# A change to a kernel

A Trainium2 kernel in raw Bass for eight cores. Each change is traced through the code before it is run; then its result is given, and at the end why.

## The inputs

From the reference program:

~~~python
kernel_name = 'mk_dlrm_tower_d1_rec_r8_9b49f5'
~~~

The reference program's inputs, by name, type and shape, before any split over the cores:

~~~text
dense_ctx: float32 [1024, 16]
ids: int32 [1024, 39]
tbl_0: float32 [1250, 16]
tbl_1: float32 [12500, 16]
tbl_2: float32 [1250, 16]
tbl_3: float32 [125000, 16]
tbl_4: float32 [12500, 16]
tbl_5: float32 [1000, 16]
tbl_6: float32 [12500, 16]
tbl_7: float32 [125000, 16]
tbl_8: float32 [1250, 16]
tbl_9: float32 [125000, 16]
tbl_10: float32 [1000, 16]
tbl_11: float32 [12500, 16]
tbl_12: float32 [1000, 16]
tbl_13: float32 [1250, 16]
tbl_14: float32 [125000, 16]
tbl_15: float32 [1250, 16]
tbl_16: float32 [12500, 16]
tbl_17: float32 [1000, 16]
tbl_18: float32 [125000, 16]
tbl_19: float32 [1250, 16]
tbl_20: float32 [1000, 16]
tbl_21: float32 [125000, 16]
tbl_22: float32 [125000, 16]
tbl_23: float32 [1000, 16]
tbl_24: float32 [125000, 16]
tbl_25: float32 [1000, 16]
tbl_26: float32 [12500, 16]
tbl_27: float32 [125000, 16]
tbl_28: float32 [125000, 16]
tbl_29: float32 [1000, 16]
tbl_30: float32 [12500, 16]
tbl_31: float32 [125000, 16]
tbl_32: float32 [1000, 16]
tbl_33: float32 [125000, 16]
tbl_34: float32 [12500, 16]
tbl_35: float32 [125000, 16]
tbl_36: float32 [12500, 16]
tbl_37: float32 [125000, 16]
tbl_38: float32 [1000, 16]
W_top1: float32 [400, 512]
b_top1: float32 [512]
W_top2: float32 [512, 256]
b_top2: float32 [256]
W_top3: float32 [256, 1]
L0_rec_f0: float32 [1521, 128]
L0_rec_f1: float32 [4992, 128]
L0_rec_f2: float32 [4992, 128]
~~~

## The kernel

This version passes the check below. Parts that the changes do not touch are left out, as marked.

~~~python
from contextlib import ExitStack
import concourse.bass as bass
from concourse import mybir
ALU = mybir.AluOpType
ACT = mybir.ActivationFunctionType
AX = mybir.AxisListType
F32 = mybir.dt.float32
F32R = mybir.dt.float32r
I32 = mybir.dt.int32
CORES = 8
BATCH = 1024
ROWS = BATCH // CORES
P = 128
F = 39
D = 16
M = 128
CR = P // D
CHUNKS = ROWS // CR
BLOCKS = [[0], [1]] + [[c, c + 1] for c in range(2, CHUNKS - 2, 2)] + [[CHUNKS - 2], [CHUNKS - 1]]
NB = len(BLOCKS)
WIDEST = 2 * P
HID1, HID2 = 512, 256
H1T, H2T = HID1 // P, HID2 // P
SH = 3
L0 = 7
XP = F + 1
KR = SH * XP
COPIES = -(-(KR + SH * (L0 - 1)) // F)
PARTS = ((0, 3), (3, 6), (6, 7))
NP = len(PARTS)
FIELDS_AT_ONCE = {1: 13, 2: 8}
GATHERS = [-(-F // FIELDS_AT_ONCE[len(b)]) for b in BLOCKS]
GATHERS_BEFORE = 15
GATHERS_IN = [4, 3, 5, 5, 5, 5, 0, 0, 0, 0]
assert GATHERS_BEFORE + sum(GATHERS_IN) == sum(GATHERS) and len(GATHERS_IN) == NB
GATHER0 = [sum(GATHERS[:b]) for b in range(NB)]
ONCHIP = 2
IDS_FIRST = GATHER0[ONCHIP]
FG = FIELDS_AT_ONCE[1]
FU = 4
GROUPS = -(-F // FU)
UNITS = [(b, c, g) for b in range(NB) for g in range(GROUPS) for c in BLOCKS[b]]
UNIT0 = [sum(GROUPS * len(x) for x in BLOCKS[:b]) for b in range(NB)]
UR = 5
PR = 8
AR = 2
W1_PIECES = [(0, 8), (8, 16), (16, 24), (24, 32), (32, 36), (36, F)]
HALF = P // 2
HR = CR // 2
WARM_FIRST, WARM_SECOND, WARM_NEXT, WARM_LAST = 10, 1, 1, 2
W1_BY_POOL = {12: (4, 5)}
LATE_FROM, LATE_AT_ONCE = 5, 3
def fields_of(g):
    return min(FU, F - FU * g)
ALONE = {0: (1, 3, 5, 6, 8), 1: (1, 3, 5, 7, 9), CHUNKS - 2: (3, 5, 7, 8, 9), CHUNKS - 1: (3, 5, 7, 8)}
def on_vector(c, g):
    if g == 0:
        return False
    if c in ALONE:
        return g in ALONE[c]
    return c % 2 == 0
VECTOR = [u for u in UNITS if on_vector(*u[1:])]
VECTOR_OF = {c: [u for u in VECTOR if u[1] == c] for c in range(CHUNKS)}
SUMMED = [c for c in range(CHUNKS) if VECTOR_OF[c]]
SEEDS = [u for u in UNITS if u[1] in SUMMED and u[2] == 0]
POOLED = [u for u in UNITS if u not in VECTOR and u not in SEEDS]
POOLED_OF = {c: [u for u in POOLED if u[1] == c] for c in range(CHUNKS)}
BY_POOL = [c for c in range(CHUNKS) if POOLED_OF[c]]
LAST = CHUNKS - 1
MIXED = [c for c in BY_POOL if c in SUMMED]
JOINED = [c for c in MIXED if c < 2]
FOLDED = [c for c in BY_POOL if c not in MIXED or c in JOINED]
BY_VECTOR = [c for c in SUMMED if c not in JOINED]
MERGE_GROUPS = (4,)
MERGED = {(b, c, g): (b, c, g + 1) for b in range(2, NB) for c in BLOCKS[b][1:] for g in MERGE_GROUPS}
SUMMANDS_OF = {c: [u for u in POOLED_OF[c] if u not in MERGED and u != UNITS[-1]] for c in range(CHUNKS)}
ADDED = [u for u in POOLED if u in SUMMANDS_OF[u[1]][1:]]
def weighed(u, fields=None):
    at = VECTOR.index(u)
    return sum(fields_of(v[2]) for v in VECTOR[:at]) + (fields_of(u[2]) if fields is None else fields)
def additions(u):
    mine = SUMMANDS_OF[u[1]]
    return ADDED.index(mine[1] if u == mine[0] else u) + 1
def merges(b):
    return [u for u in MERGED if u[0] == b]
def width(b):
    return P * len(BLOCKS[b])
def row0(b):
    return CR * BLOCKS[b][0]
def gather_rows(b, i):
    at = FIELDS_AT_ONCE[len(BLOCKS[b])]
    return min(at, F - at * i) * CR * len(BLOCKS[b])
PE_TURN, PE_G, PE_L0 = 1, 9.5, (5, 6, 8)
DVE_Z, DVE_M0, DVE_SUMS = (0, 0.5, 1.5), 8, 8.5
POOL_JOIN = 0
ACT_COLS, ACT_M0, ACT_G = 1, 7.5, (9.5, 9.5)
FIRST_TURN, FIRST_ROT, FIRST_M0, FIRST_DIAG = 1, 3, (8, 8), 6
FIRST_SPREAD, FIRST_COLS = 0, 1
FIRST_Z, FIRST_L0 = (3, 3, 4), (6, 7, 8)
W1_AFTER = {1: (2,), 4: (3,)}
ACT_DIAG, MERGE_LATER = 6.5, 3
def place(b, tenths):
    return int(tenths * len(BLOCKS[b]) * GROUPS / 10)
def parts_at(b, tenths, first):
    return [t if b == 0 else place(b, t) for t in (first if b == 0 else tenths)]
def cin_tower(nc, a, out):
    with ExitStack() as ctx:
        def sb(name, shape, dt=F32):
            return ctx.enter_context(nc.sbuf_tensor(name, shape, dt))
        def ps(name, shape):
            return ctx.enter_context(nc.psum_tensor(name, shape, F32))
        def sem(name):
            return ctx.enter_context(nc.semaphore(name))
        w0 = sb("w0", [P, L0, M])
# ... lines 115 to 123 left out
        ident = sb("ident", [P, P])
# ... lines 125 to 130 left out
        field_sel = sb("field_sel", [P, P // CR])
        e_x = sb("e_x", [P, F // FG, P])
        x_wrap = sb("x_wrap", [P, 4 * F])
        x_base = sb("x_base", [P, KR])
        base_sb = sb("base_sb", [P, P])
# ... lines 136 to 139 left out
        x_cols = sb("x_cols", [P, CHUNKS, F])
        prod = sb("prod", [P, PR, FU, M])
        acc_p = sb("acc_p", [P, AR, FU, M])
        half = sb("half", [P, 2, M])
# ... lines 144 to 149 left out
        h1 = sb("h1", [P, H1T, ROWS])
        h2 = sb("h2", [P, H2T, ROWS])
        y = sb("y", [1, ROWS])
        w1_in = g2[:, 0:F]
        w0_swapped = prod[:, 0:2].rearrange("p a f m -> p (a f) m")[:, 0:L0]
        u_ps = ps("u_ps", [P, UR, FU * M])
        m0_ps = ps("m0_ps", [P, 512])
        g_ps = [ps("g_ps_low", [P, 512]), ps("g_ps_high", [P, 512])]
        x_dram = {b: nc.dram_tensor(f"x_block{b}", (COPIES * F, CR * len(BLOCKS[b]), D), F32, kind="Internal").ap()
                  for b in range(ONCHIP, NB)}
        s_ids_first = sem("s_ids_first")
        s_ids = sem("s_ids")
        s_at_row = sem("s_at_row")
        s_ident = sem("s_ident")
        s_sel = sem("s_sel")
        s_e_x = sem("s_e_x")
        s_wrap = sem("s_wrap")
        s_rot = sem("s_rot")
        s_base_sb = sem("s_base_sb")
        s_gather = [sem(f"s_gather{col}") for col in range(sum(GATHERS))]
# ... lines 170 to 172 left out
        s_w0_in = sem("s_w0_in")
        s_masks = sem("s_masks")
        s_w1_in = [sem(f"s_w1_in{p}") for p in range(len(W1_PIECES))]
        s_w0 = sem("s_w0")
# ... lines 177 to 181 left out
        s_cols = sem("s_cols")
        s_z = sem("s_z")
# ... lines 184 to 186 left out
        s_sums0 = sem("s_sums0")
        s_u = sem("s_u")
# ... lines 189 to 213 left out
        LATE = [*((w2[:, lo:hi], a["w2"][:, lo:hi]) for lo, hi in W1_PIECES),
                (wt1[:], a["wt1"]), (wt1_ctx[:], a["wt1_ctx"]), (wt2[:], a["wt2"]),
                (wt3[:], a["wt3"]), (bt1[:], a["bt1"]), (bt2[:], a["bt2"]), (ctx_t[:], a["ctx"])]
        assert len(LATE) <= LATE_AT_ONCE * (NB - LATE_FROM)
        def load_w1(eng, p):
            lo, hi = W1_PIECES[p]
            half = (lo + hi + 1) // 2
            eng.dma_start(w1_in[:, lo:half], a["w1"][:, lo:half]).then_inc(s_w1_in[p], 16)
            eng.dma_start(w1_in[:, half:hi], a["w1"][:, half:hi]).then_inc(s_w1_in[p], 16)
        def load_w0(eng, dst, src):
            half = L0 // 2
            eng.dma_start(dst[0:KR, 0:half], src[:, 0:half]).then_inc(s_w0_in, 16)
            eng.dma_start(dst[0:KR, half:L0], src[:, half:L0]).then_inc(s_w0_in, 16)
        def h1_bank(m):
            return (u_ps[:, (len(UNITS) - UR + m) % UR] if m else m0_ps)[:, 0:ROWS]
        base_ps = m0_ps[:, 2 * P:3 * P]
        def rotated(k0, k1):
            j, at = (0, k0) if k1 <= 3 else (1, k0 - 3)
            return g_ps[j][:, P * at:P * (at + k1 - k0)].rearrange("p (k n) -> p k n", n=P)
        def wait_m1(eng, c):
            if c in BY_VECTOR:
                eng.wait_ge(s_sum, BY_VECTOR.index(c) + 1)
            else:
                eng.wait_ge(s_fold, FOLDED.index(c) + 1)
# ... lines 238 to 247 left out
        def _(sp):
            def store_x(b):
                rows, at = CR * len(BLOCKS[b]), FIELDS_AT_ONCE[len(BLOCKS[b])]
                for i in range(GATHERS[b]):
                    n, col = gather_rows(b, i), GATHER0[b] + i
                    sp.wait_ge(s_gather[col], 16)
                    sp.dma_start(bass.AP(x_dram[b].tensor, at * i * rows * D, [[D, n], [F * rows * D, COPIES], [1, D]]),
                                 emb[0:n, col, :].unsqueeze(1).broadcast_to([n, COPIES, D])).then_inc(s_stored[b], 16)
            def load_x(b):
                sp.wait_ge(s_stored[b], 16 * GATHERS[b])
                if b >= ONCHIP + 2:
                    sp.wait_ge(s_z, NP * (b - 1))
                    sp.wait_ge(s_turned, b - 1)
                n, slot = width(b), b % 2
                k1 = PARTS[0][1]
                for k, done in ((range(0, k1), s_x[b]), (None, s_x[b]), (range(k1, L0), s_x_rest[b])):
                    if k is None:
                        sp.dma_start(x_rot[0:KR, slot, L0, 0:n],
                                     bass.AP(x_dram[b].tensor, 0, [[0, SH], [n, XP], [1, n]])).then_inc(done, 16)
                    else:
                        sp.dma_start(x_rot[0:KR, slot, k.start:k.stop, 0:n],
                                     bass.AP(x_dram[b].tensor, SH * n * k.start, [[n, KR], [SH * n, len(k)], [1, n]]))\
                            .then_inc(done, 16)
            sp.dma_start(ids[:, :, 0:IDS_FIRST], a["ids"][:, :, 0:IDS_FIRST]).then_inc(s_ids_first, 16)
            sp.dma_start(ident[:], a["ident"]).then_inc(s_ident, 16)
            sp.dma_start(mask[:], a["mask"]).then_inc(s_masks, 16)
            sp.dma_start(ids[:, :, IDS_FIRST:], a["ids"][:, :, IDS_FIRST:]).then_inc(s_ids, 16)
            store_x(ONCHIP)
            for b in range(ONCHIP, NB):
                load_x(b)
                if b >= LATE_FROM:
                    for dst, src in LATE[LATE_AT_ONCE * (b - LATE_FROM):LATE_AT_ONCE * (b - LATE_FROM + 1)]:
                        sp.dma_start(dst, src).then_inc(s_late, 16)
                if b + 1 < NB:
                    store_x(b + 1)
            sp.wait_ge(s_y, 1)
            sp.dma_start(out, y[:]).then_inc(s_out, 16)
            sp.wait_ge(s_out, 16)
        @block.gpsimd
        def _(pool):
            def gather(b, i):
                n, col = gather_rows(b, i), GATHER0[b] + i
                nc.gpsimd.indirect_dma_start(
                    emb[0:n, col, :], None, a["tables"],
                    bass.IndirectOffsetOnAxis(ap=at_row[0:n, col:col + 1], axis=0)).then_inc(s_gather[col], 16)
            def add(u):
                b, c, g = u
                n, nth = fields_of(g), SUMMANDS_OF[c].index(u)
                place_in = BY_POOL.index(c)
                slot = place_in % AR
                pool.wait_ge(s_prod, POOLED.index(u) + 1)
                for merged in (v for v in MERGED if MERGED[v] == u):
                    pool.wait_ge(s_merged, list(MERGED).index(merged) + 1)
                if nth == 1:
                    if place_in >= AR:
                        old = BY_POOL[place_in - AR]
                        if old in FOLDED:
                            pool.wait_ge(s_half, FOLDED.index(old) + 1)
                        else:
                            pool.wait_ge(s_join, MIXED.index(old) + 1)
                    before = prod[:, POOLED.index(SUMMANDS_OF[c][0]) % PR, 0:n]
                else:
                    pool.wait_ge(s_add, additions(SUMMANDS_OF[c][nth - 1]))
                    before = acc_p[:, slot, 0:n]
                nc.gpsimd.tensor_tensor(acc_p[:, slot, 0:n], before, prod[:, POOLED.index(u) % PR, 0:n], ALU.add)\
                    .then_inc(s_add, 1)
            def fold(c):
                nth, slot = FOLDED.index(c), BY_POOL.index(c) % AR
                pool.wait_ge(s_add, additions(SUMMANDS_OF[c][-1]))
                if c in JOINED:
                    pool.wait_ge(s_acc, weighed(VECTOR_OF[c][-1]))
                    nc.gpsimd.tensor_tensor(acc_p[:, slot], acc_p[:, slot], acc_v[:, SUMMED.index(c) % AR], ALU.add)\
                        .then_inc(s_join, 1)
                    pool.wait_ge(s_join, MIXED.index(c) + 1)
                if nth > 0:
                    pool.wait_ge(s_fold, nth)
                nc.gpsimd.tensor_tensor(half[:], acc_p[:, slot, 0:2], acc_p[:, slot, 2:4], ALU.add).then_inc(s_half, 1)
                pool.wait_ge(s_half, nth + 1)
                nc.gpsimd.tensor_tensor(m1[:, c], half[:, 0], half[:, 1], ALU.add).then_inc(s_fold, 1)
            def w1_low(p):
                lo, hi = W1_PIECES[p]
                pool.wait_ge(s_w1_hi, p + 1)
                nc.gpsimd.tensor_tensor(w1_lo[:, lo:hi], w1_in[:, lo:hi], w1_hi[:, lo:hi].bitcast(F32),
                                        ALU.subtract).then_inc(s_w1_lo[p], 1)
# ... lines 332 to 342 left out
                gather(*todo.pop(0))
                for p in W1_BY_POOL.get(n, ()):
                    w1_low(p)
            for b in range(NB):
                mine = [u for u in POOLED if u[0] == b]
                for n, u in enumerate(mine):
                    if u in ADDED:
                        add(u)
                    share = GATHERS_IN[b]
                    for _ in range(share * (n + 1) // len(mine) - share * n // len(mine)):
                        gather(*todo.pop(0))
                    if u[1] in FOLDED and u[1] not in JOINED and u == POOLED_OF[u[1]][-1]:
                        fold(u[1])
                    if b > 0 and n == POOL_JOIN:
                        for c in BLOCKS[b - 1]:
                            if c in JOINED:
                                fold(c)
            assert not todo
        @block.scalar
        def _(act):
            def copy(dst, src, **kw):
                return nc.scalar.activation(dst, src, ACT.Copy, **kw)
            def move_cols(b):
                n, c0 = len(BLOCKS[b]), BLOCKS[b][0]
                act.wait_ge(s_turned, b + 1)
                if b < ONCHIP:
                    act.wait_ge(s_wrap, 2 * b + 1)
                copy(x_cols[:, c0:c0 + n, :], m0_ps[:, 0:F * n].rearrange("p (c f) -> p c f", f=F)).then_inc(s_cols, 1)
            def copy_base(b):
                act.wait_ge(s_rot, 3 * b + 1)
                if b > 0:
                    act.wait_ge(s_z, NP * b)
                copy(base_sb[0:KR], base_ps[0:KR]).then_inc(s_base_sb, 1)
            def m0_high(b):
                act.wait_ge(s_l0, b + 1)
                if b >= 2:
                    act.wait_ge(s_u, UNIT0[b - 1])
                copy(m0_hi[:, b % 2, 0:width(b)], m0_ps[:, 0:width(b)]).then_inc(s_m0_hi, 1)
            def move_g(b, j):
                n = len(BLOCKS[b])
                act.wait_ge(s_g, 2 * b + j + 1)
                to = g2[:, :, row0(b):row0(b) + CR * n].rearrange("p f (c j r) -> p c j f r", j=2, r=HR)[:, :, j]
                copy(to, g_ps[j][:, 0:n * (F + 1) * HR].rearrange("p (c f r) -> p c f r", c=n, r=HR))\
                    .then_inc(s_g2, 1)
            def diagonal(b):
                cs = slice(BLOCKS[b][0], BLOCKS[b][-1] + 1)
                act.wait_ge(s_cols, b + 1)
                for r in range(HR):
                    copy(x_diag[:, cs, 0:F, r], x_cols[:, cs, :], scale=mask[:, r:r + 1]).then_inc(s_diag, 1)
            def weigh(u):
                b, c, g = u
                i = UNITS.index(u)
                act.wait_ge(s_cols, b + 1)
                if u in SEEDS:
                    nth = SEEDS.index(u)
                    to, done = acc_v[:, nth % AR], s_seed
                    if nth >= AR:
                        old = SUMMED[nth - AR]
                        if old in JOINED:
                            act.wait_ge(s_join, MIXED.index(old) + 1)
                        else:
                            act.wait_ge(s_sum, BY_VECTOR.index(old) + 1)
                else:
                    nth = POOLED.index(u)
                    to, done = prod[:, nth % PR], s_prod
                    if nth >= PR:
                        if POOLED[nth - PR] in MERGED:
                            act.wait_ge(s_merged, list(MERGED).index(POOLED[nth - PR]) + 1)
                        else:
                            act.wait_ge(s_add, additions(POOLED[nth - PR]))
                act.wait_ge(s_u, i + 1)
                for f in range(fields_of(g)):
                    last = copy(to[:, f], u_ps[:, i % UR, M * f:M * (f + 1)],
                                scale=x_cols[:, c, FU * g + f:FU * g + f + 1])
                last.then_inc(done, 1)
            def w1_high(p):
                lo, hi = W1_PIECES[p]
                act.wait_ge(s_w1_in[p], 32)
                copy(w1_hi[:, lo:hi], w1_in[:, lo:hi]).then_inc(s_w1_hi, 1)
            act.wait_ge(s_ids_first, 16)
            load_w0(act, w0, a["w0"])
            load_w1(act, 0)
            load_w0(act, w0_swapped, a["w0_swapped"])
            for p in range(1, len(W1_PIECES)):
                load_w1(act, p)
            w1_high(0)
            move_cols(0)
            copy_base(0)
            w1_high(1)
            m0_high(0)
            w1_high(2)
            w1_high(3)
            act.wait_ge(s_masks, 16)
            for b in range(NB):
                for n, u in enumerate(x for x in UNITS if x[0] == b):
                    if b + 1 < NB:
                        if n == place(b, ACT_COLS):
                            move_cols(b + 1)
                        if b == 0 and n == FIRST_ROT:
                            copy_base(1)
                        if n == (place(b, ACT_M0) if b > 0 else FIRST_M0[0]):
                            m0_high(b + 1)
                    if n == (FIRST_DIAG if b == 0 else place(b, ACT_DIAG) if b + 1 < NB else 0):
                        diagonal(b)
                    for j in range(2):
                        if 0 < b < NB - 2 and n == place(b, ACT_G[j]):
                            move_g(b - 1, j)
                    if u not in VECTOR:
                        weigh(u)
                    if b == 0 and n == 1:
                        w1_high(4)
                        w1_high(5)
            for b in range(NB - 3, NB):
                for j in range(2):
                    move_g(b, j)
            act.wait_ge(s_late, 16 * len(LATE))
            for m in range(1, H1T, 2):
                act.wait_ge(s_h1_ps, m + 1)
# ... lines 461 to 464 left out
        def _(dve):
            def products(b, p):
                k0, k1 = PARTS[p]
                n, w = KR, width(b)
                if b < ONCHIP:
                    if p < 2:
                        dve.wait_ge(s_rot, 3 * b + p + 2)
                    if p == 0:
                        dve.wait_ge(s_base_sb, b + 1)
                    shifted, base = rotated(k0, k1)[0:n], base_sb[0:n].unsqueeze(1)
                else:
                    if p == 0:
                        dve.wait_ge(s_x[b], 32)
                    if p == 1:
                        dve.wait_ge(s_x_rest[b], 16)
                    shifted, base = x_rot[0:n, b % 2, k0:k1, 0:w], x_rot[0:n, b % 2, L0:L0 + 1, 0:w]
                if b > 0:
                    dve.wait_ge(s_l0, b)
                nc.vector.tensor_tensor(z[0:n, k0:k1, 0:w], shifted, base.broadcast_to([n, k1 - k0, w]), ALU.mult)\
                    .then_inc(s_z, 1)
            def selectors():
                dve.wait_ge(s_ident, 16)
                nc.vector.tensor_reduce(row_sel[:], ident[:].rearrange("p (f r) -> p r f", r=CR), AX.X, ALU.add)\
                    .then_inc(s_sel, 1)
                nc.vector.tensor_reduce(field_sel[:], ident[:].rearrange("p (f r) -> p f r", r=CR), AX.X, ALU.add)\
                    .then_inc(s_sel, 1)
            def spread_rows(b, i):
                n, col = gather_rows(b, i), GATHER0[b] + i
                dve.wait_ge(s_gather[col], 16)
                dve.wait_ge(s_sel, 2)
                if b > 0:
                    dve.wait_ge(s_turned, b)
                nc.vector.tensor_tensor(e_x[0:n, i].rearrange("p (r d) -> p r d", d=D),
                                        emb[0:n, col].unsqueeze(1).broadcast_to([n, CR, D]),
                                        row_sel[0:n].unsqueeze(2).broadcast_to([n, CR, D]), ALU.mult).then_inc(s_e_x, 1)
            def wrap_cols(b):
                dve.wait_ge(s_turned, b + 1)
                if b > 0:
                    dve.wait_ge(s_rot, 3 * b)
                nc.vector.tensor_copy(x_wrap[:].rearrange("p (w f) -> p w f", f=F),
                                      m0_ps[:, 0:F].unsqueeze(1).broadcast_to([P, 4, F])).then_inc(s_wrap, 1)
                dve.wait_ge(s_wrap, 2 * b + 1)
                nc.vector.tensor_copy(x_base[:].rearrange("p (s f) -> p s f", f=XP),
                                      x_wrap[:, 0:XP].unsqueeze(1).broadcast_to([P, SH, XP])).then_inc(s_wrap, 1)
            def m0_low(b):
                w = width(b)
                dve.wait_ge(s_m0_hi, b + 1)
                nc.vector.tensor_tensor(m0_lo[:, b % 2, 0:w], m0_ps[:, 0:w], m0_hi[:, b % 2, 0:w].bitcast(F32),
                                        ALU.subtract).then_inc(s_m0_lo, 1)
            def layer0_sums(b):
                nc.vector.tensor_reduce(sums0[:, row0(b):row0(b) + CR * len(BLOCKS[b])],
                                        m0_ps[:, 0:width(b)].rearrange("p (r d) -> p r d", d=D), AX.X, ALU.add)\
                    .then_inc(s_sums0, 1)
            def weigh(u):
                b, c, g = u
                i, slot = UNITS.index(u), SUMMED.index(c) % AR
                nth = VECTOR_OF[c].index(u)
                dve.wait_ge(s_cols, b + 1)
                if nth == 0:
                    dve.wait_ge(s_seed, SUMMED.index(c) + 1)
                dve.wait_ge(s_u, i + 1)
                for f in range(fields_of(g)):
                    acc = acc_v[:, slot, f]
                    if nth > 0:
                        dve.wait_ge(s_acc, weighed(VECTOR_OF[c][nth - 1], f + 1))
                    nc.vector.scalar_tensor_tensor(acc, u_ps[:, i % UR, M * f:M * (f + 1)],
                                                   x_cols[:, c, FU * g + f:FU * g + f + 1], acc, ALU.mult, ALU.add)\
                        .then_inc(s_acc, 1)
            def merge(u):
                one, other = POOLED.index(u), POOLED.index(MERGED[u])
                dve.wait_ge(s_prod, max(one, other) + 1)
                nc.vector.tensor_tensor(prod[:, other % PR], prod[:, one % PR], prod[:, other % PR], ALU.add)\
                    .then_inc(s_merged, 1)
            def join(c, upto):
                acc = acc_v[:, SUMMED.index(c) % AR]
                dve.wait_ge(s_acc, weighed(VECTOR_OF[c][upto - 1]))
                dve.wait_ge(s_add, additions(SUMMANDS_OF[c][-1]))
                nc.vector.tensor_tensor(acc, acc, acc_p[:, BY_POOL.index(c) % AR], ALU.add).then_inc(s_join, 1)
# ... lines 543 to 548 left out
            def sum_up(c):
                nth, acc = BY_VECTOR.index(c), acc_v[:, SUMMED.index(c) % AR]
                if c == LAST:
                    dve.wait_ge(s_last, 1)
                elif c in MIXED:
                    dve.wait_ge(s_join, MIXED.index(c) + 1)
                else:
                    dve.wait_ge(s_acc, weighed(VECTOR_OF[c][-1]))
                nc.vector.tensor_tensor(acc[:, 0:2], acc[:, 0:2], acc[:, 2:4], ALU.add).then_inc(s_sum_half, 1)
                dve.wait_ge(s_sum_half, nth + 1)
                nc.vector.tensor_tensor(m1[:, c], acc[:, 0], acc[:, 1], ALU.add).then_inc(s_sum, 1)
            def w1_low(p):
                lo, hi = W1_PIECES[p]
                dve.wait_ge(s_w1_hi, p + 1)
                nc.vector.tensor_tensor(w1_lo[:, lo:hi], w1_in[:, lo:hi], w1_hi[:, lo:hi].bitcast(F32),
                                        ALU.subtract).then_inc(s_w1_lo[p], 1)
            selectors()
            dve.wait_ge(s_masks, 16)
            nc.vector.tensor_copy(x_diag[:, :, F, :], mask[:].unsqueeze(1).broadcast_to([P, CHUNKS, HR]))\
                .then_inc(s_mask_field, 1)
            spread_rows(0, 0)
            spread_rows(0, 1)
            spread_rows(0, 2)
            wrap_cols(0)
            w1_low(0)
            dve.wait_ge(s_w0_in, 64)
            nc.vector.tensor_tensor(w0[0:KR], w0[0:KR], w0_swapped[0:KR], ALU.add).then_inc(s_w0, 1)
            for p in range(NP):
                products(0, p)
            w1_low(1)
            m0_low(0)
            layer0_sums(0)
            for b in range(NB):
                for n, u in enumerate(x for x in UNITS if x[0] == b):
                    if b == 0 and n == FIRST_SPREAD:
                        for i in range(GATHERS[1]):
                            spread_rows(1, i)
                    if b == 0 and n == FIRST_COLS:
                        wrap_cols(1)
                    if b + 1 < NB:
                        for p in range(NP):
                            if n == parts_at(b, DVE_Z, FIRST_Z)[p]:
                                products(b + 1, p)
                        if n == (place(b, DVE_M0) if b > 0 else FIRST_M0[1]):
                            m0_low(b + 1)
                        if n == place(b, DVE_SUMS):
                            layer0_sums(b + 1)
                    for merged in merges(b):
                        if n == UNITS.index(MERGED[merged]) - UNIT0[b] + MERGE_LATER:
                            merge(merged)
                    if b == NB - 1 and n == 0:
                        for c in BLOCKS[b - 1]:
                            join(c, len(VECTOR_OF[c]))
                            sum_up(c)
                    for p in W1_AFTER.get(n, ()) if b == 0 else ():
                        w1_low(p)
                    if u in VECTOR:
                        weigh(u)
                        if u[1] in BY_VECTOR and u[1] not in MIXED and u == VECTOR_OF[u[1]][-1]:
# ... lines 608 to 622 left out
        def _(pe):
            def place_cols(b, i):
                n = gather_rows(b, i)
                pe.wait_ge(s_e_x, GATHER0[b] + i + 1)
                if b > 0 and i == 0:
                    pe.wait_ge(s_sums0, b)
                last = nc.tensor.matmul(m0_ps[:, FG * i:FG * (i + 1)], e_x[0:n, i], field_sel[0:n, 0:FG],
                                        start=True, stop=True)
                if i == GATHERS[b] - 1:
                    last.then_inc(s_turned, 1)
            def rotate_x(b):
                pe.wait_ge(s_wrap, 2 * b + 2)
                pe.wait_ge(s_cols, b + 1)
                if b > 0:
                    pe.wait_ge(s_z, NP * b)
                nc.tensor.transpose(base_ps[0:KR], x_base[:], ident[:]).then_inc(s_rot, 1)
                for k in range(L0):
                    last = nc.tensor.transpose(rotated(k, k + 1)[0:KR, 0], x_wrap[:, SH * k:SH * k + KR], ident[:])
                    if k in (2, L0 - 1):
                        last.then_inc(s_rot, 1)
            def turn_x(b):
                pe.wait_ge(s_x[b], 32)
                if b > 0:
                    pe.wait_ge(s_sums0, b)
                for k in range(len(BLOCKS[b])):
                    last = nc.tensor.transpose(m0_ps[:, F * k:F * (k + 1)],
                                               x_rot[0:F, b % 2, L0, P * k:P * (k + 1)], ident[0:F, 0:F])
                last.then_inc(s_turned, 1)
            def layer0(b, p):
                w = width(b)
                if p == 0:
                    pe.wait_ge(s_cols, b + 1)
                    pe.wait_ge(s_w0, 1)
                pe.wait_ge(s_z, NP * b + p + 1)
                for k in range(*PARTS[p]):
                    last = nc.tensor.matmul(m0_ps[:, 0:w], w0[0:KR, k], z[0:KR, k, 0:w],
                                            start=(k == 0), stop=(k == L0 - 1))
                if p == NP - 1:
                    last.then_inc(s_l0, 1)
            def inner_products(i):
                b, c, g = UNITS[i]
                if i == UNIT0[b]:
                    pe.wait_ge(s_m0_hi, b + 1)
                lo, hi = FU * g, FU * g + fields_of(g)
                if b == 0:
                    piece = next(p for p, (f0, f1) in enumerate(W1_PIECES) if hi <= f1)
                    pe.wait_ge(s_w1_lo[piece], 1)
                if i >= UR:
                    wait_bank(pe, i - UR)
                cols = slice(P * BLOCKS[b].index(c), P * (BLOCKS[b].index(c) + 1))
                m_hi, m_lo = m0_hi[:, b % 2, cols], m0_lo[:, b % 2, cols]
                w_hi = w1_hi[:, lo:hi].rearrange("p f m -> p (f m)")
                w_lo = w1_lo[:, lo:hi].rearrange("p f m -> p (f m)")
                bank = u_ps[:, i % UR, 0:(hi - lo) * M]
                nc.tensor.matmul(bank, m_hi, w_hi, start=True, stop=False)
                nc.tensor.matmul(bank, m_hi, w_lo, start=False, stop=False)
                if i == UNIT0[b]:
                    pe.wait_ge(s_m0_lo, b + 1)
                nc.tensor.matmul(bank, m_lo, w_hi, start=False, stop=True).then_inc(s_u, 1)
            def layer2_sums(b):
                pe.wait_ge(s_diag, HR * (b + 1))
                if b == 0:
                    pe.wait_ge(s_mask_field, 1)
                else:
                    pe.wait_ge(s_g2, 2 * b)
                for c in BLOCKS[b]:
                    wait_m1(pe, c)
                n = (F + 1) * HR
                for k, c in enumerate(BLOCKS[b]):
                    for j in range(2):
                        on = slice(HALF * j, HALF * (j + 1))
                        last = nc.tensor.matmul(g_ps[j][:, n * k:n * (k + 1)], m1[on, c],
                                                x_diag[on, c].rearrange("p f r -> p (f r)"), start=True, stop=True)
                        if c == BLOCKS[b][-1]:
                            last.then_inc(s_g, 1)
# ... lines 698 to 703 left out
            def hidden1(m, k, values, w):
                last = nc.tensor.matmul(h1_bank(m), w[:, P * m:P * (m + 1)], values, start=(k == 0), stop=(k == 3))
                if k == 3:
                    last.then_inc(s_h1_ps, 1)
# ... lines 708 to 718 left out
            def output():
# ... lines 720 to 723 left out
                last.then_inc(s_y_ps, 1)
            def keep_warm(n, bank, numbers):
                for _ in range(n):
                    nc.tensor.matmul(bank, ident[:], numbers, start=True, stop=True)
            pe.wait_ge(s_ident, 16)
            keep_warm(WARM_FIRST, u_ps[:, UR - 1, 0:P], ident[:])
            for i in range(GATHERS[0]):
                place_cols(0, i)
            rotate_x(0)
            for p in range(NP):
                layer0(0, p)
            keep_warm(WARM_SECOND, u_ps[:, UR - 1, 0:P], ident[:])
            for b in range(NB):
                for n in range(GROUPS * len(BLOCKS[b])):
                    if b + 1 < NB:
                        if b > 0 and n == place(b, PE_TURN):
                            turn_x(b + 1)
                        if b == 0 and n == FIRST_TURN:
                            for i in range(GATHERS[1]):
                                place_cols(1, i)
                        if b == 0 and n == FIRST_ROT:
                            rotate_x(1)
                        for p in range(NP):
                            if n == parts_at(b, PE_L0, FIRST_L0)[p]:
                                layer0(b + 1, p)
                    if 0 < b < NB - 2 and n == place(b, PE_G):
                        layer2_sums(b - 1)
                    inner_products(UNIT0[b] + n)
            layer2_sums(NB - 3)
            layer2_sums(NB - 2)
            pe.wait_ge(s_late, 16 * len(LATE))
            pe.wait_ge(s_sums0, NB)
            for m in range(H1T):
                if m > 0:
# ... lines 758 to 775 left out
def kernel(**inputs):
# ... lines 777 to 792 left out
    w0 = np.zeros((KR, L0, M), f0.dtype)
    w0_swapped = np.zeros((KR, L0, M), f0.dtype)
# ... lines 795 to 818 left out
    for core in range(CORES):
        mine = slice(ROWS * core, ROWS * (core + 1))
# ... lines 821 to 824 left out
    args = {k[3:]: nc.dram_tensor(k, v.shape, mybir.dt.from_np(v.dtype), kind="ExternalInput").ap()
            for k, v in per_core[0].items()}
    out = nc.dram_tensor("out", (ROWS, 1), F32, kind="ExternalOutput").ap()
# ... lines 828 to 831 left out
~~~

## The check

Each version is built for the chip and then run in the instruction-level simulator with its race detector on. The run must end, and the outputs must be finite and agree with the reference within bounds. A version can fail by a data race, a semaphore race, a deadlock, NaN or inf, wrong values, a read of memory that it has not written, or a refusal by the build. The simulator fills memory that was never written with NaN and refuses most reads of bytes that still belong to an earlier tile. The race detector takes semaphore waits and drains, with what follows from them, as order. Queue order serves between TensorE's matmuls and transposes, except in the row-tile case below; on another engine it does not order a compute instruction's write after an earlier compute instruction's read, whatever the distance. It also counts as data races, when nothing orders them, two engines on one PSUM bank and 32-partition quadrant, reads included; two matmuls from different row tiles of one tiling mode into one bank and quadrant; and two Pool instructions in which different Q7 cores both read or both write the same 16 partitions, the cores being counted from each operand's start partition. A wait on an engine's compute instruction covers its earlier compute instructions. Most reads of SBUF or PSUM bytes last written under another tensor's name are refused, padding included.

## Change 1, to the kernel above

~~~diff
--- before.py
+++ after.py
@@ -30,8 +30,8 @@
 NP = len(PARTS)
 FIELDS_AT_ONCE = {1: 13, 2: 8}
 GATHERS = [-(-F // FIELDS_AT_ONCE[len(b)]) for b in BLOCKS]
-GATHERS_BEFORE = 15
-GATHERS_IN = [4, 3, 5, 5, 5, 5, 0, 0, 0, 0]
+GATHERS_BEFORE = 13
+GATHERS_IN = [0, 4, 7, 6, 6, 6, 0, 0, 0, 0]
 assert GATHERS_BEFORE + sum(GATHERS_IN) == sum(GATHERS) and len(GATHERS_IN) == NB
 GATHER0 = [sum(GATHERS[:b]) for b in range(NB)]
 ONCHIP = 2
@@ -39,16 +39,22 @@
 FG = FIELDS_AT_ONCE[1]
 FU = 4
 GROUPS = -(-F // FU)
-UNITS = [(b, c, g) for b in range(NB) for g in range(GROUPS) for c in BLOCKS[b]]
-UNIT0 = [sum(GROUPS * len(x) for x in BLOCKS[:b]) for b in range(NB)]
+START = [(0, g) for g in range(6)] + [(1, 0), (1, 1), (1, 2), (0, 6), (1, 3), (0, 7), (1, 4), (1, 5), (0, 8),
+                                     (1, 6), (0, 9), (1, 7), (1, 8), (1, 9)]
+UNITS = [(c, c, g) for c, g in START]
+UNITS += [(b, c, g) for b in range(ONCHIP, NB) for g in range(GROUPS) for c in BLOCKS[b]]
+PHASES = range(1, NB)
+UNITS_IN = {b: [u for u in UNITS if max(u[0], 1) == b] for b in PHASES}
+FIRST_UNIT = [min(i for i, u in enumerate(UNITS) if u[0] == b) for b in range(NB)]
+LAST_UNIT = [max(i for i, u in enumerate(UNITS) if u[0] == b) for b in range(NB)]
 UR = 5
 PR = 8
 AR = 2
-W1_PIECES = [(0, 8), (8, 16), (16, 24), (24, 32), (32, 36), (36, F)]
+W1_PIECES = [(0, 8), (8, 16), (16, 20), (20, 24), (24, 28), (28, 32), (32, 36), (36, F)]
 HALF = P // 2
 HR = CR // 2
-WARM_FIRST, WARM_SECOND, WARM_NEXT, WARM_LAST = 10, 1, 1, 2
-W1_BY_POOL = {12: (4, 5)}
+WARM_FIRST, WARM_BETWEEN, WARM_SECOND, WARM_NEXT, WARM_LAST = 6, 2, 1, 1, 2
+W1_BY_POOL = {10: (2, 3), 11: (4, 5), 12: (6, 7)}
 LATE_FROM, LATE_AT_ONCE = 5, 3
 def fields_of(g):
     return min(FU, F - FU * g)
@@ -90,19 +96,19 @@
 def gather_rows(b, i):
     at = FIELDS_AT_ONCE[len(BLOCKS[b])]
     return min(at, F - at * i) * CR * len(BLOCKS[b])
-PE_TURN, PE_G, PE_L0 = 1, 9.5, (5, 6, 8)
-DVE_Z, DVE_M0, DVE_SUMS = (0, 0.5, 1.5), 8, 8.5
+TURN_AT, COLS_AT = {1: 6.5, 2: 5}, {1: 6.5, 2: 5.5}
+Z_AT = {1: (7, 7.5, 8), 2: (5, 5.5, 6.5), 3: (1, 1.5, 2.5)}
+L0_AT = {1: (8, 8.5, 9), 2: (7, 7.5, 8.5)}
+M0_AT, SUMS_AT = {1: (9.5, 9.5), 2: (8.5, 8.5)}, {1: 9.5, 2: 9}
+PE_G, ACT_G, PE_G_FIRST, ACT_G_FIRST = 9.5, (9.5, 9.5), 5, (6, 6.5)
 POOL_JOIN = 0
-ACT_COLS, ACT_M0, ACT_G = 1, 7.5, (9.5, 9.5)
-FIRST_TURN, FIRST_ROT, FIRST_M0, FIRST_DIAG = 1, 3, (8, 8), 6
-FIRST_SPREAD, FIRST_COLS = 0, 1
-FIRST_Z, FIRST_L0 = (3, 3, 4), (6, 7, 8)
-W1_AFTER = {1: (2,), 4: (3,)}
-ACT_DIAG, MERGE_LATER = 6.5, 3
+ACT_DIAG, ACT_DIAG_FIRST, MERGE_LATER = 6.5, (1, 3), 3
+SECOND_PLACE, SECOND_ROT, SECOND_L0, SECOND_Z, SECOND_M0 = 2, 3, 5, 3, 6
+HIGH_AT = {2: (4,), 4: (5,), 8: (6, 7)}
 def place(b, tenths):
-    return int(tenths * len(BLOCKS[b]) * GROUPS / 10)
-def parts_at(b, tenths, first):
-    return [t if b == 0 else place(b, t) for t in (first if b == 0 else tenths)]
+    return int(tenths * len(UNITS_IN[b]) / 10)
+def parts_at(b, table, usual):
+    return [place(b, t) for t in table.get(b, usual)]
 def cin_tower(nc, a, out):
     with ExitStack() as ctx:
         def sb(name, shape, dt=F32):
@@ -150,6 +156,7 @@
         h1 = sb("h1", [P, H1T, ROWS])
         h2 = sb("h2", [P, H2T, ROWS])
         y = sb("y", [1, ROWS])
+        warm = sb("warm", [P, 1])
         w1_in = g2[:, 0:F]
         w0_swapped = prod[:, 0:2].rearrange("p a f m -> p (a f) m")[:, 0:L0]
         u_ps = ps("u_ps", [P, UR, FU * M])
@@ -157,6 +164,7 @@
         g_ps = [ps("g_ps_low", [P, 512]), ps("g_ps_high", [P, 512])]
         x_dram = {b: nc.dram_tensor(f"x_block{b}", (COPIES * F, CR * len(BLOCKS[b]), D), F32, kind="Internal").ap()
                   for b in range(ONCHIP, NB)}
+        s_warm = sem("s_warm")
         s_ids_first = sem("s_ids_first")
         s_ids = sem("s_ids")
         s_at_row = sem("s_at_row")
@@ -217,16 +225,18 @@
         assert len(LATE) <= LATE_AT_ONCE * (NB - LATE_FROM)
         def load_w1(eng, p):
             lo, hi = W1_PIECES[p]
-            half = (lo + hi + 1) // 2
-            eng.dma_start(w1_in[:, lo:half], a["w1"][:, lo:half]).then_inc(s_w1_in[p], 16)
-            eng.dma_start(w1_in[:, half:hi], a["w1"][:, half:hi]).then_inc(s_w1_in[p], 16)
+            for f in range(lo, hi, FU):
+                n = min(FU, hi - f)
+                eng.dma_start(w1_in[:, f:f + n], a["w1"][:, f:f + n]).then_inc(s_w1_in[p], 16)
         def load_w0(eng, dst, src):
             half = L0 // 2
             eng.dma_start(dst[0:KR, 0:half], src[:, 0:half]).then_inc(s_w0_in, 16)
             eng.dma_start(dst[0:KR, half:L0], src[:, half:L0]).then_inc(s_w0_in, 16)
         def h1_bank(m):
             return (u_ps[:, (len(UNITS) - UR + m) % UR] if m else m0_ps)[:, 0:ROWS]
-        base_ps = m0_ps[:, 2 * P:3 * P]
+        cols_ps = [m0_ps[:, 0:F], u_ps[:, UR - 1, 0:F]]
+        base_ps = [m0_ps[:, 2 * P:3 * P], u_ps[:, UR - 1, P:2 * P]]
+        spare_ps = u_ps[:, UR - 2, 0:P]
         def rotated(k0, k1):
             j, at = (0, k0) if k1 <= 3 else (1, k0 - 3)
             return g_ps[j][:, P * at:P * (at + k1 - k0)].rearrange("p (k n) -> p k n", n=P)
@@ -272,6 +282,9 @@
             sp.dma_start(ident[:], a["ident"]).then_inc(s_ident, 16)
             sp.dma_start(mask[:], a["mask"]).then_inc(s_masks, 16)
             sp.dma_start(ids[:, :, IDS_FIRST:], a["ids"][:, :, IDS_FIRST:]).then_inc(s_ids, 16)
+            sp.wait_ge(s_gather[0], 16)
+            for p in range(len(W1_PIECES)):
+                load_w1(sp, p)
             store_x(ONCHIP)
             for b in range(ONCHIP, NB):
                 load_x(b)
@@ -343,20 +356,18 @@
                 gather(*todo.pop(0))
                 for p in W1_BY_POOL.get(n, ()):
                     w1_low(p)
-            for b in range(NB):
-                mine = [u for u in POOLED if u[0] == b]
+            for b in PHASES:
+                mine = [u for u in UNITS_IN[b] if u in POOLED]
                 for n, u in enumerate(mine):
                     if u in ADDED:
                         add(u)
                     share = GATHERS_IN[b]
                     for _ in range(share * (n + 1) // len(mine) - share * n // len(mine)):
                         gather(*todo.pop(0))
-                    if u[1] in FOLDED and u[1] not in JOINED and u == POOLED_OF[u[1]][-1]:
+                    if u[1] in FOLDED and u[1] != 1 and u == POOLED_OF[u[1]][-1]:
                         fold(u[1])
-                    if b > 0 and n == POOL_JOIN:
-                        for c in BLOCKS[b - 1]:
-                            if c in JOINED:
-                                fold(c)
+                    if b == ONCHIP and n == POOL_JOIN:
+                        fold(1)
             assert not todo
         @block.scalar
         def _(act):
@@ -367,16 +378,17 @@
                 act.wait_ge(s_turned, b + 1)
                 if b < ONCHIP:
                     act.wait_ge(s_wrap, 2 * b + 1)
-                copy(x_cols[:, c0:c0 + n, :], m0_ps[:, 0:F * n].rearrange("p (c f) -> p c f", f=F)).then_inc(s_cols, 1)
+                cols = cols_ps[b] if b < ONCHIP else m0_ps[:, 0:F * n]
+                copy(x_cols[:, c0:c0 + n, :], cols.rearrange("p (c f) -> p c f", f=F)).then_inc(s_cols, 1)
             def copy_base(b):
                 act.wait_ge(s_rot, 3 * b + 1)
                 if b > 0:
                     act.wait_ge(s_z, NP * b)
-                copy(base_sb[0:KR], base_ps[0:KR]).then_inc(s_base_sb, 1)
+                copy(base_sb[0:KR], base_ps[b][0:KR]).then_inc(s_base_sb, 1)
             def m0_high(b):
                 act.wait_ge(s_l0, b + 1)
                 if b >= 2:
-                    act.wait_ge(s_u, UNIT0[b - 1])
+                    act.wait_ge(s_u, LAST_UNIT[b - 2] + 1)
                 copy(m0_hi[:, b % 2, 0:width(b)], m0_ps[:, 0:width(b)]).then_inc(s_m0_hi, 1)
             def move_g(b, j):
                 n = len(BLOCKS[b])
@@ -417,41 +429,47 @@
                 last.then_inc(done, 1)
             def w1_high(p):
                 lo, hi = W1_PIECES[p]
-                act.wait_ge(s_w1_in[p], 32)
+                act.wait_ge(s_w1_in[p], 16 * -(-(hi - lo) // FU))
                 copy(w1_hi[:, lo:hi], w1_in[:, lo:hi]).then_inc(s_w1_hi, 1)
-            act.wait_ge(s_ids_first, 16)
             load_w0(act, w0, a["w0"])
-            load_w1(act, 0)
             load_w0(act, w0_swapped, a["w0_swapped"])
-            for p in range(1, len(W1_PIECES)):
-                load_w1(act, p)
-            w1_high(0)
+            act.wait_ge(s_warm, 1)
+            copy(warm[:], warm[:])
             move_cols(0)
             copy_base(0)
+            w1_high(0)
             w1_high(1)
             m0_high(0)
             w1_high(2)
             w1_high(3)
-            act.wait_ge(s_masks, 16)
-            for b in range(NB):
-                for n, u in enumerate(x for x in UNITS if x[0] == b):
+            for b in PHASES:
+                for n, u in enumerate(UNITS_IN[b]):
+                    if b == 1 and n == SECOND_PLACE:
+                        move_cols(1)
+                    for p in HIGH_AT.get(n, ()) if b == 1 else ():
+                        w1_high(p)
+                    if b == 1 and n == SECOND_PLACE:
+                        copy_base(1)
+                    if b == 1 and n == SECOND_M0:
+                        m0_high(1)
                     if b + 1 < NB:
-                        if n == place(b, ACT_COLS):
+                        if n == place(b, COLS_AT.get(b, 1)):
                             move_cols(b + 1)
-                        if b == 0 and n == FIRST_ROT:
-                            copy_base(1)
-                        if n == (place(b, ACT_M0) if b > 0 else FIRST_M0[0]):
+                        if n == place(b, M0_AT.get(b, (7.5, 8))[0]):
                             m0_high(b + 1)
-                    if n == (FIRST_DIAG if b == 0 else place(b, ACT_DIAG) if b + 1 < NB else 0):
+                    for early in range(ONCHIP):
+                        if b == ONCHIP and n == place(b, ACT_DIAG_FIRST[early]):
+                            act.wait_ge(s_masks, 16)
+                            diagonal(early)
+                    if b >= ONCHIP and n == (place(b, ACT_DIAG) if b + 1 < NB else 0):
                         diagonal(b)
                     for j in range(2):
-                        if 0 < b < NB - 2 and n == place(b, ACT_G[j]):
+                        if b == ONCHIP and n == place(b, ACT_G_FIRST[j]):
+                            move_g(0, j)
+                        if ONCHIP <= b < NB - 2 and n == place(b, ACT_G[j]):
                             move_g(b - 1, j)
                     if u not in VECTOR:
                         weigh(u)
-                    if b == 0 and n == 1:
-                        w1_high(4)
-                        w1_high(5)
             for b in range(NB - 3, NB):
                 for j in range(2):
                     move_g(b, j)
@@ -502,7 +520,7 @@
                 if b > 0:
                     dve.wait_ge(s_rot, 3 * b)
                 nc.vector.tensor_copy(x_wrap[:].rearrange("p (w f) -> p w f", f=F),
-                                      m0_ps[:, 0:F].unsqueeze(1).broadcast_to([P, 4, F])).then_inc(s_wrap, 1)
+                                      cols_ps[b].unsqueeze(1).broadcast_to([P, 4, F])).then_inc(s_wrap, 1)
                 dve.wait_ge(s_wrap, 2 * b + 1)
                 nc.vector.tensor_copy(x_base[:].rearrange("p (s f) -> p s f", f=XP),
                                       x_wrap[:, 0:XP].unsqueeze(1).broadcast_to([P, SH, XP])).then_inc(s_wrap, 1)
@@ -562,46 +580,50 @@
                 dve.wait_ge(s_w1_hi, p + 1)
                 nc.vector.tensor_tensor(w1_lo[:, lo:hi], w1_in[:, lo:hi], w1_hi[:, lo:hi].bitcast(F32),
                                         ALU.subtract).then_inc(s_w1_lo[p], 1)
+            nc.vector.memset(warm[:], 0.0).then_inc(s_warm, 1)
             selectors()
             dve.wait_ge(s_masks, 16)
             nc.vector.tensor_copy(x_diag[:, :, F, :], mask[:].unsqueeze(1).broadcast_to([P, CHUNKS, HR]))\
                 .then_inc(s_mask_field, 1)
             spread_rows(0, 0)
             spread_rows(0, 1)
+            dve.wait_ge(s_w0_in, 64)
+            nc.vector.tensor_tensor(w0[0:KR], w0[0:KR], w0_swapped[0:KR], ALU.add).then_inc(s_w0, 1)
             spread_rows(0, 2)
             wrap_cols(0)
-            w1_low(0)
-            dve.wait_ge(s_w0_in, 64)
-            nc.vector.tensor_tensor(w0[0:KR], w0[0:KR], w0_swapped[0:KR], ALU.add).then_inc(s_w0, 1)
             for p in range(NP):
                 products(0, p)
+            w1_low(0)
             w1_low(1)
             m0_low(0)
+            for i in range(GATHERS[1]):
+                spread_rows(1, i)
             layer0_sums(0)
-            for b in range(NB):
-                for n, u in enumerate(x for x in UNITS if x[0] == b):
-                    if b == 0 and n == FIRST_SPREAD:
-                        for i in range(GATHERS[1]):
-                            spread_rows(1, i)
-                    if b == 0 and n == FIRST_COLS:
+            for b in PHASES:
+                for n, u in enumerate(UNITS_IN[b]):
+                    if b == 1 and n == SECOND_PLACE - 1:
                         wrap_cols(1)
+                    if b == 1 and n == SECOND_Z:
+                        for p in range(NP):
+                            products(1, p)
+                    if b == 1 and n == SECOND_M0 - 1:
+                        m0_low(1)
+                        layer0_sums(1)
                     if b + 1 < NB:
                         for p in range(NP):
-                            if n == parts_at(b, DVE_Z, FIRST_Z)[p]:
+                            if n == parts_at(b, Z_AT, (0, 0.5, 1.5))[p]:
                                 products(b + 1, p)
-                        if n == (place(b, DVE_M0) if b > 0 else FIRST_M0[1]):
+                        if n == place(b, M0_AT.get(b, (7.5, 8))[1]):
                             m0_low(b + 1)
-                        if n == place(b, DVE_SUMS):
+                        if n == place(b, SUMS_AT.get(b, 8.5)):
                             layer0_sums(b + 1)
                     for merged in merges(b):
-                        if n == UNITS.index(MERGED[merged]) - UNIT0[b] + MERGE_LATER:
+                        if n == UNITS_IN[b].index(MERGED[merged]) + MERGE_LATER:
                             merge(merged)
                     if b == NB - 1 and n == 0:
                         for c in BLOCKS[b - 1]:
                             join(c, len(VECTOR_OF[c]))
                             sum_up(c)
-                    for p in W1_AFTER.get(n, ()) if b == 0 else ():
-                        w1_low(p)
                     if u in VECTOR:
                         weigh(u)
                         if u[1] in BY_VECTOR and u[1] not in MIXED and u == VECTOR_OF[u[1]][-1]:
@@ -624,9 +646,7 @@
             def place_cols(b, i):
                 n = gather_rows(b, i)
                 pe.wait_ge(s_e_x, GATHER0[b] + i + 1)
-                if b > 0 and i == 0:
-                    pe.wait_ge(s_sums0, b)
-                last = nc.tensor.matmul(m0_ps[:, FG * i:FG * (i + 1)], e_x[0:n, i], field_sel[0:n, 0:FG],
+                last = nc.tensor.matmul(cols_ps[b][:, FG * i:FG * (i + 1)], e_x[0:n, i], field_sel[0:n, 0:FG],
                                         start=True, stop=True)
                 if i == GATHERS[b] - 1:
                     last.then_inc(s_turned, 1)
@@ -635,7 +655,7 @@
                 pe.wait_ge(s_cols, b + 1)
                 if b > 0:
                     pe.wait_ge(s_z, NP * b)
-                nc.tensor.transpose(base_ps[0:KR], x_base[:], ident[:]).then_inc(s_rot, 1)
+                nc.tensor.transpose(base_ps[b][0:KR], x_base[:], ident[:]).then_inc(s_rot, 1)
                 for k in range(L0):
                     last = nc.tensor.transpose(rotated(k, k + 1)[0:KR, 0], x_wrap[:, SH * k:SH * k + KR], ident[:])
                     if k in (2, L0 - 1):
@@ -653,6 +673,8 @@
                 if p == 0:
                     pe.wait_ge(s_cols, b + 1)
                     pe.wait_ge(s_w0, 1)
+                    if b == 1:
+                        pe.wait_ge(s_sums0, 1)
                 pe.wait_ge(s_z, NP * b + p + 1)
                 for k in range(*PARTS[p]):
                     last = nc.tensor.matmul(m0_ps[:, 0:w], w0[0:KR, k], z[0:KR, k, 0:w],
@@ -661,7 +683,7 @@
                     last.then_inc(s_l0, 1)
             def inner_products(i):
                 b, c, g = UNITS[i]
-                if i == UNIT0[b]:
+                if i == FIRST_UNIT[b]:
                     pe.wait_ge(s_m0_hi, b + 1)
                 lo, hi = FU * g, FU * g + fields_of(g)
                 if b == 0:
@@ -676,7 +698,7 @@
                 bank = u_ps[:, i % UR, 0:(hi - lo) * M]
                 nc.tensor.matmul(bank, m_hi, w_hi, start=True, stop=False)
                 nc.tensor.matmul(bank, m_hi, w_lo, start=False, stop=False)
-                if i == UNIT0[b]:
+                if i == FIRST_UNIT[b]:
                     pe.wait_ge(s_m0_lo, b + 1)
                 nc.tensor.matmul(bank, m_lo, w_hi, start=False, stop=True).then_inc(s_u, 1)
             def layer2_sums(b):
@@ -726,29 +748,38 @@
                 for _ in range(n):
                     nc.tensor.matmul(bank, ident[:], numbers, start=True, stop=True)
             pe.wait_ge(s_ident, 16)
-            keep_warm(WARM_FIRST, u_ps[:, UR - 1, 0:P], ident[:])
+            keep_warm(WARM_FIRST, spare_ps, ident[:])
             for i in range(GATHERS[0]):
                 place_cols(0, i)
+                keep_warm(WARM_BETWEEN, spare_ps, ident[:])
             rotate_x(0)
+            keep_warm(WARM_BETWEEN, spare_ps, ident[:])
             for p in range(NP):
                 layer0(0, p)
-            keep_warm(WARM_SECOND, u_ps[:, UR - 1, 0:P], ident[:])
-            for b in range(NB):
-                for n in range(GROUPS * len(BLOCKS[b])):
+            keep_warm(WARM_SECOND, spare_ps, ident[:])
+            for b in PHASES:
+                for n, u in enumerate(UNITS_IN[b]):
+                    if b == 1 and n == SECOND_PLACE:
+                        for i in range(GATHERS[1]):
+                            place_cols(1, i)
+                    if b == 1 and n == SECOND_ROT:
+                        rotate_x(1)
+                    if b == 1 and n == SECOND_L0:
+                        for p in range(NP):
+                            layer0(1, p)
                     if b + 1 < NB:
-                        if b > 0 and n == place(b, PE_TURN):
+                        if n == place(b, TURN_AT.get(b, 1)):
                             turn_x(b + 1)
-                        if b == 0 and n == FIRST_TURN:
-                            for i in range(GATHERS[1]):
-                                place_cols(1, i)
-                        if b == 0 and n == FIRST_ROT:
-                            rotate_x(1)
                         for p in range(NP):
-                            if n == parts_at(b, PE_L0, FIRST_L0)[p]:
+                            if n == parts_at(b, L0_AT, (5, 6, 8))[p]:
                                 layer0(b + 1, p)
-                    if 0 < b < NB - 2 and n == place(b, PE_G):
+                    if b == ONCHIP and n == place(b, PE_G_FIRST):
+                        layer2_sums(0)
+                    if ONCHIP <= b < NB - 2 and n == place(b, PE_G):
                         layer2_sums(b - 1)
-                    inner_products(UNIT0[b] + n)
+                    if b == 1 and n == UR - 1:
+                        pe.wait_ge(s_base_sb, 2)
+                    inner_products(UNITS.index(u))
             layer2_sums(NB - 3)
             layer2_sums(NB - 2)
             pe.wait_ge(s_late, 16 * len(LATE))
~~~

### Trace

1. The diff, hunk by hunk.
 - Constants: `GATHERS_BEFORE` 13 and a new `GATHERS_IN`. `START` interleaves chunks 0 and 1 in `UNITS`; `PHASES`, `UNITS_IN`, `FIRST_UNIT` and `LAST_UNIT` are new; `UNIT0` goes. `W1_PIECES` has eight pieces; `W1_BY_POOL` changes.
 - Placement tables, `place`, `parts_at`.
 - `warm` in SBUF, `s_warm`; `load_w1` splits by four fields; `cols_ps`, `base_ps` and `spare_ps` use u_ps banks 4 and 3.
 - SP: w1 loads after `s_gather[0]`.
 - Pool: phase loop; `fold(0)` at its last pooled unit, `fold(1)` in phase 2.
 - ACT: warm copy, `m0_high` wait, `w1_high` counts, diagonals 0 and 1 moved to phase 2.
 - DVE: memset, reordered prologue, phase loop, `cols_ps[b]`.
 - PE: `s_sums0` wait moved from `place_cols` to `layer0(1)`; warm matmuls to bank 3; `s_base_sb` wait before unit 4.

2. Counts. GATHERS is 3,3, six times 5, 3,3 = 42; 13+4+7+6+6+6 = 42. START holds 6+14 = 20 pairs, each (c, g) once, so `UNITS` stays at 160. `LATE` is 8+7 = 15, and `LATE_AT_ONCE * (NB - LATE_FROM)` = 3*5 = 15, so the assert holds exactly and all are issued.

3. Do the w1 waits match? `act.wait_ge(s_w1_in[p], 16 * -(-(hi - lo) // FU))` gives 32 for (0,8) and (8,16), 16 for the four-field pieces and for (36,39). `load_w1` issues 2, 2, 1... DMAs. Full totals, so the data has landed, as the Trainium skill requires of DMA semaphores. The list `s_w1_in` follows `len(W1_PIECES)`; the declaration of `s_w1_lo` is left out.

4. w1 order across engines. ACT runs pieces 0 to 3 before the loop, 4 at n=2, 5 at n=4, 6 and 7 at n=8, so `s_w1_hi` equals p+1 in order. DVE lowers 0 and 1; Pool lowers 2,3 at n=10, 4,5 at n=11, 6,7 at n=12, inside 13 early gathers (the loop header is left out). Block 0 units wait on pieces 0,0,1,1,2,3,4,5,6,7. Block 1 units wait on none: (1,6) follows (0,6), (1,7) follows (0,7), (1,8) follows (0,8), (1,9) follows (0,9). Each is covered by PE's earlier wait.

5. Can Pool's waits close a cycle? Pool n=12 needs ACT n=8, which needs units up to 6 weighed. Unit 4 needs piece 2 and unit 5 piece 3, both from Pool n=10. Unit 6 needs `m0_high(1)` at ACT n=6 and `m0_low(1)` at DVE n=5. Unit 9 first needs piece 4 and unit 14 piece 6. Nothing ACT does before n=8 needs pieces 4 to 7 lowered. Pool n=11 needs ACT n=4, which needs gathers 3 to 5 only. No cycle.

6. The second block on bank 4. PE n=2 `place_cols(1)` waits `s_e_x` 6 (DVE prologue, gathers 3 to 5) and writes bank 4, untouched before since warm matmuls now use bank 3. DVE n=1 `wrap_cols(1)` waits `s_turned` 2 and reads it; PE needs nothing from DVE n=1 for units 0 and 1. ACT n=2 `move_cols(1)` waits `s_wrap` 3, so DVE's PSUM read is over. PE n=3 `rotate_x(1)` waits `s_wrap` 4, `s_cols` 2 and `s_z` 3, then writes columns 128:256 of bank 4. ACT `copy_base(1)` waits `s_rot` 4. Before unit 4 PE waits `s_base_sb` 2. Every reader of the bank is finished when unit 4 writes it.

7. Is the dropped `s_sums0` wait needed elsewhere? m0_ps is next written by `layer0(1, 0)` at PE n=5, which waits `pe.wait_ge(s_sums0, 1)`. `layer0_sums(0)` follows `m0_low(0)`, which waited `s_m0_hi` 1; `copy_base(0)` is earlier still on ACT. All m0_ps readers are covered. For `layer0(0)` in the same bank as `base_ps[0]`, `s_z` 1 implies `s_base_sb` 1.

8. Rest of phase 1. DVE n=3 `products(1)` waits `s_rot` 5 and 6, `s_base_sb` 2 and `s_l0` 1. PE n=5 layer0 waits `s_z` 4 to 6. ACT n=6 has weighed unit 4 and waits `s_l0` 2. At n=13 `turn_x(2)` waits `s_x[2]` 32 and `s_sums0` 2, given at DVE n=5; block 2 gathers are columns 6 to 10, before the loop. `products(2)` runs at DVE n=14,15,16, layer0(2) at PE n=16,17,18, `m0_high(2)` and `m0_low(2)` at n=19. `m0_high(2)` waits `LAST_UNIT[0] + 1` = 17, so slot 0 is no longer read by block 0.

9. Interleaved order in the summing counters. POOLED in phase 1: (0,2),(0,4),(1,2),(0,7),(1,4),(1,6),(0,9),(1,8), exactly PR=8, so no slot wait occurs there. ADDED numbers: (0,4)=1, (0,7)=2, (1,4)=3, (1,6)=4, (0,9)=5, (1,8)=6; Pool issues in that order. `fold(0)` waits `s_add` 5 and `s_acc` through (0,8), DVE n=14. VECTOR follows UNITS as DVE does, so `weighed` agrees. For the eight slots that phase 1 filled, `additions` gives 1,1,3,2,3,4,5,6 in phase 2, all reachable.

10. Folds and joins. FOLDED is 0,1,3,...,13. `fold(0)` at pooled n=6 and `fold(1)` at phase 2 n=0 keep that order, and `s_join` 1 then 2. The chunk 2 seed waits `s_join` 1, chunk 4 waits 2. Chunk 3 reuses acc_p slot 0 after `s_half` 1, chunk 5 slot 1 after `s_half` 2.

11. Does `move_g` overwrite `w1_in` too early? It waits `s_g` 1 from `layer2_sums(0)` at PE phase 2 n=10, and PE waited `s_w1_lo` for all eight pieces by unit 16. Those imply ACT's reads as well. Diagonals fall at ACT n=2, 6, 13 in order 0,1,2, giving `s_diag` 4, 8, 12. `move_g(0)` at n=12 and 13 gives `s_g2` 2, then `layer2_sums(1)` at n=19. g_ps was last read by `products(1)`, closed by `s_z` 6 in layer0(1).

12. w0 load without the ids wait: `w0_swapped` lies in prod slots 0 and 1. The first prod write waits `s_u` 3, PE waited `s_w0` 1 in layer0, and DVE waited all four DMAs (64). `warm` is memset by DVE, and `s_warm` 1 precedes the ACT copy; both are legal SBUF operands.

13. Later gathers: phase 1 issues 13 to 16 (block 3 ends at 15), phase 2 reaches 23, phase 3 reaches 29, phase 4 35, phase 5 41. Block 5 (to 25) is needed in phase 4 and block 6 (to 30) in phase 5. SP's `s_gather[0]` wait depends only on DMAs already issued. In phase 2 layer0(3) ends at PE n=17, with m0 steps at n=17. The wait `LAST_UNIT[1] + 1` = 20 is reachable.

14. `add_last`, `hidden2`, `kernel`, `layer2`, `output` and `wait_bank` are partly left out, so a stale use of `UNIT0` there cannot be excluded; the printed uses are all replaced.

15. Weighing: no printed line gives a fault. The riskiest new access is the reuse of u_ps bank 4 for block 1's columns and base, closed by `pe.wait_ge(s_base_sb, 2)` before unit 4. A pass is expected.

Verdict before the run: it passes the check (chance of passing: 85 in 100).

### Result

The version passed the check. It also gave the right result on a Trainium2 chip.

## Why change 1 passed

A near version failed with a data race:

~~~text
PsumBankConflict: PSUM bank conflict (core 0): Activation READ(u_ps) and the earlier PE WRITE(u_ps) both use PSUM bank 4, partitions 0-31, and nothing orders them: the earlier instruction is PE instruction #59 and engine Activation is only synchronized with PE instructions through #46.
Prior Instruction I-2330 :  PE Matmult out=[dt.float32@u_ps_set+2048:[[2560, 128], [1, 512]]] in=[dt.float32r@w1_hi_set+2048:[[4992, 128], [1, 512]], dt.float32r@m0_lo_set:[[512, 128], [1, 128]]] start_tensor_calc=False stop_tensor_calc=True tile_size=(128, 128) tile_position=(0, 0)  update:S[s_u]++1
[cut]
~~~

From that version to this one:

~~~diff
--- before.py
+++ after.py
@@ -778,4 +778,6 @@
                     if ONCHIP <= b < NB - 2 and n == place(b, PE_G):
                         layer2_sums(b - 1)
+                    if b == 1 and n == UR - 1:
+                        pe.wait_ge(s_base_sb, 2)
                     inner_products(UNITS.index(u))
             layer2_sums(NB - 3)
~~~

The easiest place to break is the new double use of `u_ps` bank 4. `base_ps[1]` is `u_ps[:, UR - 1, P:2 * P]`. At n=3 `rotate_x(1)` transposes into it, and ACT's `copy_base(1)` reads it. Unit 4 goes to bank `4 % UR` = 4, and `if i >= UR:` gives it no bank wait. The columns of block 1 in that bank are safe already: `rotate_x` waits `s_wrap` 4 and `s_cols` 2. Only the base copy needs a further order, and `pe.wait_ge(s_base_sb, 2)` at `n == UR - 1` supplies it.

The near version lacks exactly those two lines. Its message names an ACT read and a PE write in bank 4. The write starts at `u_ps_set+2048` (4 × 512), reads `w1_hi_set+2048` (field 16) and updates `s_u`, so it is unit 4's third matmul.

The printed part of the message does not show the read's instruction. It is `copy_base(1)`, which waits `s_rot` 4 from the base transpose of `rotate_x(1)`. Counting only matmuls and transposes from PE's start, that transpose is number 46; 7 transposes and two units of 3 matmuls follow it, which is 13, the distance from #46 to #59.

The rule is in the message and in the check's text. The Trainium skill adds that two engines on one bank and quadrant collide even at different addresses; here unit 4 also overwrites the base's own columns, since its output fills the bank. The `products(1)` wait on `s_base_sb` comes too late to help: PE waits for the `s_z` of `products(1)` only in `layer0(1)` at n=5, after unit 4.

The trace in hindsight. The forecast was right. Step 6 decided it: it follows bank 4 through its readers and closes on `pe.wait_ge(s_base_sb, 2)`, the line that the near version lacks.

Step 5 is false in "needs gathers 3 to 5 only": ACT reaches n=4 after `move_cols(0)` too, which needs gathers 0 to 2, so it is gathers 0 to 5. All precede Pool n=11, so its conclusion stands.

Step 13's "depends only on DMAs already issued" is false: `s_gather[0]` comes from a gather that Pool issues. The code in front of Pool's early gathers is left out.

Steps 4 and 5 rest partly on that left-out loop header. Step 14 left open a stale `UNIT0` in unseen lines; the pass settles that for the build and run.

To carry over. When a change lends a PSUM bank of a rotating ring to another use, check that the first ring write to that bank waits for the last reader of the loan, because a guard such as `if i >= UR` skips the first trip round the ring.
